# A change to a kernel

A Trainium2 kernel in Tile. Each change is traced through the code before it is run; then its result is given, and at the end why.

## The inputs

From the reference program:

~~~python
kernel_name = 'mk_conv_preact_d2_conv_nhwc192_2ff76a'
~~~

The reference program's inputs, by name, type and shape:

~~~text
x: float32 [4, 64, 64, 192]
L0_conv_in_proj_weight: float32 [768, 192]
L0_conv_out_proj_weight: float32 [192, 384]
L0_conv_x_proj_weight: float32 [4, 44, 384]
L0_conv_dt_projs_weight: float32 [4, 384, 12]
L0_conv_dt_projs_bias: float32 [4, 384]
L0_conv_A_logs: float32 [1536, 16]
L0_conv_Ds: float32 [1536]
L0_conv_out_norm_weight: float32 [384]
L0_conv_out_norm_bias: float32 [384]
L1_conv_W_in: float32 [192, 768]
L1_conv_conv_w: float32 [384, 1, 3, 3]
L1_conv_conv_b: float32 [384]
L1_conv_W_x: float32 [384, 44]
L1_conv_W_dt: float32 [12, 384]
L1_conv_b_dt: float32 [384]
L1_conv_A_log: float32 [384, 16]
L1_conv_D_param: float32 [384]
L1_conv_W_out: float32 [384, 192]
L1_conv_gamma: float32 [384]
L1_conv_beta: float32 [384]
~~~

## The kernel

This version passes the check below. Parts that the changes do not touch are left out, as marked.

~~~python
import math
from contextlib import ExitStack
import numpy as np
import concourse.bass as bass
import concourse.tile as tile
from concourse import mybir
from concourse._compat import with_exitstack
F32 = mybir.dt.float32
AF = mybir.ActivationFunctionType
ALU = mybir.AluOpType
NB, HW, CH = 4, 64, 192
L = HW * HW
DI, NS, DR, KD = 384, 16, 12, 4
ND = DI // 128
CB, NC2 = 96, 2
LC = 512
NCH = L // LC
NG = 2
NXD = DR + 2 * NS
NX = 64
NJ = LC // 128
LN_1E12 = math.log(1e12)
GN_EPS = 1e-5
ALL_ZERO = -105.0
def bc(ap, axis, n):
    ap = ap.unsqueeze(axis)
    shape = list(ap.shape)
    shape[axis] = n
    return ap.to_broadcast(shape)
class Layer:
    def __init__(self, tc, ctx, consts, second, w, scratch, alive=None):
        nc = tc.nc
        self.tc, self.second, self.w = tc, second, w
        self.alive = alive
        self.ident, self.group, self.onesm, self.one = consts
        self.xg_dram, self.bc_pool = scratch
        self.n_xp = 1 if second else KD
        wp = ctx.enter_context(tc.tile_pool(name=f"w{second:d}", bufs=1))
        def load(name, shape):
            t = wp.tile(shape, F32, name=f"{name}_{second:d}")
            nc.sync.dma_start(t, w[name])
            return t
        self.w_xp = load("w_xp", [128, ND, self.n_xp, NXD])
        self.w_dt = load("w_dt", [DR, self.n_xp, DI])
        self.b_dt = load("b_dt", [128, self.n_xp, ND])
        self.gamma = load("gamma", [128, ND])
        self.beta = load("beta", [128, ND])
        self.A = load("A_log", [128, self.n_xp, ND, NS])
        nc.scalar.activation(self.A, self.A, AF.Exp)
        nc.vector.tensor_scalar_mul(self.A, self.A, -1.0)
        if alive is not None:
            self.A_max = wp.tile([128, ND], F32, name="A_max")
            nc.vector.tensor_reduce(self.A_max, self.A[:, 0], mybir.AxisListType.X, ALU.max)
        d = load("D", [128, self.n_xp, ND])
        self.dsum = wp.tile([128, ND], F32, name=f"dsum_{second:d}")
        if second:
            self.cw = load("conv_w", [128, ND, 9])
            self.cb = load("conv_b", [128, ND])
            nc.vector.tensor_scalar_mul(self.dsum, d[:, 0, :], float(KD))
        else:
            nc.vector.tensor_add(self.dsum, d[:, 0, :], d[:, 1, :])
            nc.vector.tensor_add(self.dsum, self.dsum, d[:, 2, :])
            nc.vector.tensor_add(self.dsum, self.dsum, d[:, 3, :])
        self.ln_eps = wp.tile([128, 1], F32, name=f"ln_eps_{second:d}")
        nc.vector.memset(self.ln_eps, 1e-5 if second else 1e-6)
        self.gn_eps = wp.tile([128, 1], F32, name=f"gn_eps_{second:d}")
        nc.vector.memset(self.gn_eps, GN_EPS)
        self.ln_q = wp.tile([128, 1], F32, name=f"ln_q_{second:d}")
        nc.vector.memset(self.ln_q, LN_1E12)
    def run(self, src, dst):
        tc = self.tc
        with tc.tile_pool(name="u", bufs=1) as pu:
            self.u = pu.tile([128, ND, L], F32, name="u")
            self.project(src)
            with tc.tile_pool(name="y", bufs=1) as py:
                self.y = py.tile([128, ND, L], F32, name="y")
                self.scans()
                self.finish(src, dst)
    def project(self, src):
        nc, tc, second = self.tc.nc, self.tc, self.second
        with ExitStack() as ctx:
            pool = lambda name, bufs, **k: ctx.enter_context(tc.tile_pool(name=name, bufs=bufs, **k))
# ... lines 83 to 85 left out
            w_in = ps.tile([CB, NC2, 2 * DI], F32, name="w_in")
            nc.sync.dma_start(w_in, self.w["w_in"])
            xT = px.tile([CB, NC2, L], F32, name="xT")
            stats = ps.tile([CB, NC2, NCH, nc.vector.BN_STATS_DIM], F32, name="stats")
            for t in range(NCH):
                xl = pl.tile([128, LC // 128, CH], F32, name="xl")
                nc.sync.dma_start(xl, src[t * LC : (t + 1) * LC, :].rearrange("(j p) c -> p j c", p=128))
                for i in range(NC2):
                    tp = pt.tile([CB, LC], F32, name="tp")
# ... lines 95 to 98 left out
            mv = ps.tile([CB, NC2, 2], F32, name="mv")
            for i in range(NC2):
                nc.vector.bn_aggr(mv[:, i, :], stats[:, i].rearrange("p t s -> p (t s)"))
            g1 = pt.tile([CB, 2 * NC2], F32, name="g1", tag="tp")
            nc.tensor.matmul(g1, self.group, mv.rearrange("p i s -> p (i s)"), start=True, stop=True)
            gs = ps.tile([CB, NC2, 2], F32, name="gs")
            nc.vector.tensor_copy(gs.rearrange("p i s -> p (i s)"), g1)
            dm = ps.tile([CB, NC2], F32, name="dm")
            nc.vector.tensor_sub(dm, mv[:, :, 0], gs[:, :, 0])
            nc.vector.tensor_mul(dm, dm, dm)
            g2 = pt.tile([CB, NC2], F32, name="g2", tag="tp")
            nc.tensor.matmul(g2, self.group, dm, start=True, stop=True)
            rs = ps.tile([CB, NC2], F32, name="rs")
# ... lines 112 to 118 left out
            def in_proj(e, t):
                pp = pm.tile([128, LC], F32, name="pp")
                for i in range(NC2):
                    nc.tensor.matmul(
                        pp,
                        w_in[:, i, e * 128 : (e + 1) * 128],
                        xT[:, i, t * LC : (t + 1) * LC],
                        start=(i == 0),
                        stop=(i == NC2 - 1),
                    )
                return pp
            if second:
                pd, pc = pool("dg", 2), pool("pad", 2)
                rows = LC // HW
                for e in range(ND):
                    dg = pd.tile([128, 9, 128], F32, name="dg")
                    for tap in range(9):
                        nc.vector.tensor_scalar_mul(dg[:, tap, :], self.ident, self.cw[:, e, tap : tap + 1])
                    pad = pc.tile([128, HW + 2, HW + 2], F32, name="pad")
# ... lines 138 to 143 left out
                    for t in range(NCH):
                        cp = pm.tile([128, LC], F32, name="pp")
# ... lines 146 to 159 left out
            for t in range(NCH):
                zg = pl.tile([128, ND, LC], F32, name="zg", bufs=2)
# ... lines 162 to 164 left out
    def scans(self):
        nc, tc, second = self.tc.nc, self.tc, self.second
        with ExitStack() as ctx:
            pool = lambda name, bufs, **k: ctx.enter_context(tc.tile_pool(name=name, bufs=bufs, **k))
# ... lines 169 to 172 left out
            def view(t, k, c):
                if k % 2 == 0:
                    return t[..., c * LC : (c + 1) * LC].rearrange("... (a b) -> ... a b", b=HW)
                n = LC // HW
                order = "p d (h w) -> p d w h" if len(t.shape) == 3 else "p (h w) -> p w h"
                v = t.rearrange(order, w=HW)
                return v[:, :, c * n : (c + 1) * n, :] if len(t.shape) == 3 else v[:, c * n : (c + 1) * n, :]
            def fold(ap):
                return ap.rearrange("... (a b) -> ... a b", b=HW)
            def along(ap, k):
                return ap if k < 2 else ap[:, ::-1]
            def last(ap, k):
                return ap[..., LC - 1 : LC] if k < 2 else ap[..., 0:1]
            cum_before = {}
# ... lines 187 to 190 left out
            def prepare(k, c, first):
                ws = 0 if second else k
                xp = ps_x.tile([NXD, LC], F32, name="xp")
                for d in range(ND):
                    nc.tensor.matmul(
                        xp, self.w_xp[:, d, ws, :], view(self.u[:, d, :], k, c), start=(d == 0), stop=(d == ND - 1)
                    )
                xd = pv.tile([NXD, LC], F32, name="xd")
                nc.scalar.copy(xd, xp)
                rows = self.bc_pool.tile([2 * NS, LC], F32, name="rows")
                nc.sync.dma_start(rows, xd[DR:NXD, :])
                dt = pv.tile([128, ND, LC], F32, name="dt")
                e = pv.tile([128, ND, LC], F32, name="dtu")
                w = pv.tile([128, ND, LC], F32, name="cum", bufs=2 if second else 1)
                for d in range(ND):
                    dp = ps_d.tile([128, LC], F32, name="dp")
                    nc.tensor.matmul(
                        dp, self.w_dt[:, ws, d * 128 : (d + 1) * 128], xd[0:DR, :], start=True, stop=True
                    )
                    bias = self.b_dt[:, ws, d : d + 1]
                    nc.scalar.activation(dt[:, d, :], dp, AF.Relu, bias=bias)
                    nc.scalar.activation(e[:, d, :], dp, AF.Abs, bias=bias)
                nc.scalar.activation(e, e, AF.Exp, scale=-1.0)
                nc.scalar.activation(w, e, AF.Identity, bias=self.one)
                nc.vector.scalar_tensor_tensor(e, w, 1.0, e, ALU.subtract, ALU.subtract)
                nc.scalar.activation(w, w, AF.Ln)
                nc.vector.tensor_sub(w, w, e)
                nc.vector.tensor_add(dt, dt, w)
                dtu = e
                for d in range(ND):
                    nc.vector.tensor_mul(fold(dtu[:, d, :]), fold(dt[:, d, :]), view(self.u[:, d, :], k, c))
                if second:
                    cum = w
                    for d in range(ND):
                        nc.vector.tensor_tensor_scan(
                            along(cum[:, d, :], k),
                            self.one.to_broadcast([128, LC]),
                            along(dt[:, d, :], k),
                            0.0 if first else last(cum_before["cum"][:, d, :], k),
                            ALU.mult,
                            ALU.add,
                        )
                    cum_before["cum"] = cum
                    if short:
                        end = pv.tile([128, ND, 1], F32, name="end")
                        nc.vector.tensor_mul(end, last(cum, k), self.A_max.unsqueeze(2))
                        top = pv.tile([128, 1], F32, name="top")
                        nc.vector.tensor_reduce(
                            top, end.rearrange("p d o -> p (d o)"), mybir.AxisListType.X, ALU.max
                        )
                        nc.vector.tensor_max(self.alive, self.alive, top)
                return dt, dtu, w, rows
# ... lines 243 to 248 left out
            for at, (k, c, first) in enumerate(items):
                ws = 0 if second else k
                dt, dtu, cum, rows = ready
                yp = [ps_y.tile([128, LC], F32, name="yp") for _ in range(ND)]
                for g in range(NS // NG):
                    bct = pb.tile([128, NG, 2, LC], F32, name="bct")
# ... lines 255 to 258 left out
                    a = pw.tile([128, NG, ND, LC], F32, name="a")
                    x = pw.tile([128, NG, ND, LC], F32, name="x")
# ... lines 261 to 291 left out
                    carry[g] = pk.tile([128, NG, ND], F32, name=f"carry{g}")
# ... lines 293 to 313 left out
    def finish(self, src, dst):
        nc, tc = self.tc.nc, self.tc
        with ExitStack() as ctx:
            pool = lambda name, bufs, **k: ctx.enter_context(tc.tile_pool(name=name, bufs=bufs, **k))
            pl, pw = pool("fl", 2), pool("fw", 2)
            pm = pool("fm", 4, space=bass.MemoryType.PSUM)
            po = pool("fo", 4, space=bass.MemoryType.PSUM)
            nj = LC // 128
            w_out = ctx.enter_context(tc.tile_pool(name="fc", bufs=1)).tile([128, ND, CH], F32, name="w_out")
            nc.sync.dma_start(w_out, self.w["w_out"])
            for t in range(NCH):
                pos = lambda a: a[t * LC : (t + 1) * LC, :].rearrange("(j p) c -> p j c", p=128)
                zg = pl.tile([128, ND, LC], F32, name="zg")
                nc.sync.dma_start(zg, self.xg_dram[t])
                xl = pl.tile([128, nj, CH], F32, name="xl")
                nc.sync.dma_start(xl, pos(src))
                yt = self.y[:, :, t * LC : (t + 1) * LC]
                mean = pm.tile([128, LC], F32, name="mean", tag="m")
                for d in range(ND):
                    nc.tensor.matmul(mean, self.onesm, yt[:, d, :], start=(d == 0), stop=(d == ND - 1))
                dif = pw.tile([128, ND, LC], F32, name="dif")
                nc.vector.tensor_sub(dif, yt, bc(mean, 1, ND))
                sq = pw.tile([128, ND, LC], F32, name="sq")
                nc.scalar.activation(sq, dif, AF.Square)
                var = pm.tile([128, LC], F32, name="var", tag="m")
                for d in range(ND):
                    nc.tensor.matmul(var, self.onesm, sq[:, d, :], start=(d == 0), stop=(d == ND - 1))
                rs = pw.tile([128, LC], F32, name="rs")
                nc.scalar.activation(rs, var, AF.Sqrt, bias=self.ln_eps)
                nc.vector.reciprocal(rs, rs)
                nc.vector.tensor_mul(dif, dif, bc(rs, 1, ND))
                for d in range(ND):
                    nc.vector.tensor_scalar(
                        dif[:, d, :], dif[:, d, :], self.gamma[:, d : d + 1], self.beta[:, d : d + 1], ALU.mult, ALU.add
                    )
                nc.vector.tensor_mul(dif, dif, zg)
                ot = pw.tile([128, nj, CH], F32, name="ot")
                for j in range(nj):
                    op = po.tile([128, CH], F32, name="op")
                    for d in range(ND):
                        nc.tensor.matmul(
                            op,
                            dif[:, d, j * 128 : (j + 1) * 128],
                            w_out[:, d, :],
                            start=(d == 0),
                            stop=(d == ND - 1),
                        )
                    nc.vector.tensor_add(ot[:, j, :], op, xl[:, j, :])
                nc.sync.dma_start(pos(dst), ot)
class FirstLayer:
    def __init__(self, tc, ctx, consts, w, gate, bc_pool, dram):
        nc = tc.nc
        self.tc, self.w = tc, w
        self.ident, self.group, self.one = consts
        self.gate, self.bc_pool = gate, bc_pool
        self.uT_dram, self.y_dram = dram
        wp = ctx.enter_context(tc.tile_pool(name="wf", bufs=1))
        def load(name, shape):
            t = wp.tile(shape, F32, name=f"{name}_f")
            nc.sync.dma_start(t, w[name])
            return t
        self.w_xp = load("w_xq", [128, ND, KD, NX])
        self.w_dt = load("w_dtb", [DR + 1, KD, DI])
        self.gamma = load("gamma", [128, ND])
        self.beta = load("beta", [128, ND])
        self.A = load("A_log", [128, KD, ND, NS])
        nc.scalar.activation(self.A, self.A, AF.Exp)
        nc.vector.tensor_scalar_mul(self.A, self.A, -1.0)
        self.xbias = load("x_bias", [NX, 1])
        self.ln_eps = wp.tile([128, 1], F32, name="ln_eps_f")
        nc.vector.memset(self.ln_eps, 1e-6)
        self.gn_eps = wp.tile([128, 1], F32, name="gn_eps_f")
        nc.vector.memset(self.gn_eps, GN_EPS)
    def run(self, src, dst):
        with self.tc.tile_pool(name="u", bufs=1) as pu:
            self.u = pu.tile([128, ND, L], F32, name="u")
            self.project(src)
            self.scans()
        self.finish(src, dst)
    def project(self, src):
        nc, tc = self.tc.nc, self.tc
        with ExitStack() as ctx:
            pool = lambda name, bufs, **k: ctx.enter_context(tc.tile_pool(name=name, bufs=bufs, **k))
            px, pl, ps = pool("xT", 1), pool("ld", 3), pool("st", 1)
            pm = pool("pm", 4, space=bass.MemoryType.PSUM)
            pt = pool("pt", 2, space=bass.MemoryType.PSUM)
            pq = pool("pq", 2, space=bass.MemoryType.PSUM)
            w_in = ps.tile([CB, NC2, 2 * DI], F32, name="w_in")
            nc.sync.dma_start(w_in, self.w["w_in"])
            d4 = ps.tile([128, KD, DI], F32, name="d4")
            nc.sync.dma_start(d4, self.w["D_rows"].partition_broadcast(128))
            dsum = ps.tile([128, DI], F32, name="dsum")
# ... lines 406 to 408 left out
            xT = px.tile([CB, NC2, L], F32, name="xT")
            stats = ps.tile([CB, NC2, NCH, nc.vector.BN_STATS_DIM], F32, name="stats")
            for t in range(NCH):
                xl = pl.tile([128, LC // 128, CH], F32, name="xl")
                nc.sync.dma_start(xl, src[t * LC : (t + 1) * LC, :].rearrange("(j p) c -> p j c", p=128))
                for i in range(NC2):
                    tp = pt.tile([CB, LC], F32, name="tp")
                    for j in range(LC // 128):
                        nc.tensor.transpose(tp[:, j * 128 : (j + 1) * 128], xl[:, j, i * CB : (i + 1) * CB], self.ident)
                    nc.scalar.copy(xT[:, i, t * LC : (t + 1) * LC], tp)
                    nc.vector.bn_stats(stats[:, i, t, :], tp)
            mv = ps.tile([CB, NC2, 2], F32, name="mv")
            for i in range(NC2):
                nc.vector.bn_aggr(mv[:, i, :], stats[:, i].rearrange("p t s -> p (t s)"))
            g1 = pt.tile([CB, 2 * NC2], F32, name="g1", tag="tp")
            nc.tensor.matmul(g1, self.group, mv.rearrange("p i s -> p (i s)"), start=True, stop=True)
            gs = ps.tile([CB, NC2, 2], F32, name="gs")
            nc.vector.tensor_copy(gs.rearrange("p i s -> p (i s)"), g1)
            dm = ps.tile([CB, NC2], F32, name="dm")
            nc.vector.tensor_sub(dm, mv[:, :, 0], gs[:, :, 0])
            nc.vector.tensor_mul(dm, dm, dm)
            g2 = pt.tile([CB, NC2], F32, name="g2", tag="tp")
            nc.tensor.matmul(g2, self.group, dm, start=True, stop=True)
            rs = ps.tile([CB, NC2], F32, name="rs")
            nc.vector.tensor_add(rs, gs[:, :, 1], g2)
            nc.scalar.activation(rs, rs, AF.Sqrt, bias=self.gn_eps[:CB])
            nc.vector.reciprocal(rs, rs)
            for t in range(NCH):
                for i in range(NC2):
                    part = xT[:, i, t * LC : (t + 1) * LC]
                    nc.vector.tensor_scalar(part, part, gs[:, i, 0:1], rs[:, i : i + 1], ALU.subtract, ALU.mult)
            def in_proj(e, t):
                pp = pm.tile([128, LC], F32, name="pp")
                for i in range(NC2):
                    nc.tensor.matmul(
                        pp,
                        w_in[:, i, e * 128 : (e + 1) * 128],
                        xT[:, i, t * LC : (t + 1) * LC],
                        start=(i == 0),
                        stop=(i == NC2 - 1),
                    )
                return pp
            for t in range(NCH):
                for e in range(ND):
                    nc.scalar.copy(self.u[:, e, t * LC : (t + 1) * LC], in_proj(e, t))
                ut = pl.tile([128, NJ, DI], F32, name="ut", bufs=2)
                du = pl.tile([128, NJ, DI], F32, name="du", bufs=2)
                for j in range(NJ):
                    q = pq.tile([128, DI], F32, name="q")
                    for e in range(ND):
                        at = t * LC + j * 128
                        nc.tensor.transpose(q[:, e * 128 : (e + 1) * 128], self.u[:, e, at : at + 128], self.ident)
                    nc.scalar.copy(ut[:, j, :], q)
                    nc.vector.tensor_mul(du[:, j, :], q, dsum)
                rows = lambda a: a[t * LC : (t + 1) * LC, :].rearrange("(j p) e -> p j e", p=128)
                nc.sync.dma_start(rows(self.uT_dram), ut)
                nc.sync.dma_start(rows(self.y_dram), du)
            for t in range(NCH):
                zg = pl.tile([128, ND, LC], F32, name="zg", bufs=2)
# ... lines 468 to 470 left out
    def scans(self):
        nc, tc = self.tc.nc, self.tc
        with ExitStack() as ctx:
            pool = lambda name, bufs, **k: ctx.enter_context(tc.tile_pool(name=name, bufs=bufs, **k))
            p1, p2, p3, p4 = pool("b1", 1), pool("b2", 2), pool("b3", 3), pool("b4", 4)
            pk = pool("ca", 2)
            ps_y = pool("psy", 1, space=bass.MemoryType.PSUM)
            ps_x = pool("psx", 3, space=bass.MemoryType.PSUM)
            ps_m = pool("psm", 2, space=bass.MemoryType.PSUM)
            ident = self.ident
            n8 = LC // HW
            def view(t, k, c):
                if k % 2 == 0:
                    return t[:, c * LC : (c + 1) * LC].rearrange("p (a b) -> p a b", b=HW)
                return t.rearrange("p (h w) -> p w h", w=HW)[:, c * n8 : (c + 1) * n8, :]
            def along(ap, k):
                return ap if k < 2 else ap[:, ::-1]
            def last(ap, k):
                return ap[..., LC - 1 : LC] if k < 2 else ap[..., 0:1]
            def rows(tile_, dram, k, c):
                if k % 2 == 0:
                    return [(tile_, dram[c * LC : (c + 1) * LC, :].rearrange("(j p) e -> p j e", p=128))]
                v = dram.rearrange("(h w) e -> w h e", w=HW)[c * n8 : (c + 1) * n8]
                v = v.rearrange("(j s) h e -> s h j e", s=2)
                return [(tile_[s * HW : (s + 1) * HW], v[s]) for s in range(2)]
            def load(name, dram, k, c):
                t = p1.tile([128, NJ, DI], F32, name=name)
                for to, of in rows(t, dram, k, c):
                    nc.sync.dma_start(to, of)
                return t
            class Item:
                def __init__(self, k, c):
                    self.k, self.c = k, c
                    self.yold = None
                    self.first = c == (0 if k < 2 else NCH - 1)
                def project(self, d):
                    if d == 0:
                        self.xp = ps_m.tile([NX, LC], F32, name="xp", tag="m")
                    u = view(self_u[:, d, :], self.k, self.c)
                    nc.tensor.matmul(self.xp, w_xp[:, d, self.k, :], u, start=(d == 0), stop=(d == ND - 1))
                def rows_out(self):
                    self.xd = p2.tile([NX, LC], F32, name="xd")
                    nc.vector.tensor_scalar(self.xd, self.xp, xbias, None, ALU.add)
                    self.rows = bc_pool.tile([NS, LC], F32, name="rows")
                    nc.sync.dma_start(self.rows, self.xd[48:64, :])
                    self.uT = load("uT", uT_dram, self.k, self.c)
                    bp = ps_m.tile([128, NJ, NS], F32, name="bp", tag="m")
                    for j in range(NJ):
                        nc.tensor.transpose(bp[:, j, :], self.xd[32:48, j * 128 : (j + 1) * 128], ident[32:48, 32:48])
                    self.bT = p2.tile([128, NJ, NS], F32, name="bT")
                    nc.vector.tensor_copy(self.bT, bp)
                def dt_rows(self, d):
                    dp = ps_m.tile([128, LC], F32, name="dp", tag="m")
                    w = w_dt[:, self.k, d * 128 : (d + 1) * 128]
                    nc.tensor.matmul(dp, w, self.xd[0 : DR + 1, :], start=True, stop=True)
                    return dp
                def absolute(self, d):
                    if d == 0:
                        self.e = p1.tile([128, ND, LC], F32, name="e")
                    nc.scalar.activation(self.e[:, d, :], self.dt_rows(d), AF.Abs)
                def exp(self):
                    nc.scalar.activation(self.e, self.e, AF.Exp, scale=-1.0)
                def plus(self):
                    self.wl = p1.tile([128, ND, LC], F32, name="wl")
                    self.dt = p2.tile([128, ND, LC], F32, name="dt")
                    nc.gpsimd.tensor_scalar(self.wl, self.e, 1.0, 1.0, ALU.add, ALU.mult)
                    nc.gpsimd.tensor_scalar(self.dt, self.wl, -1.0, 1.0, ALU.add, ALU.mult)
                def log(self):
                    nc.scalar.activation(self.wl, self.wl, AF.Ln)
                    nc.gpsimd.tensor_tensor(self.e, self.e, self.dt, ALU.subtract)
                def total(self):
                    nc.gpsimd.tensor_tensor(self.e, self.e, self.wl, ALU.add)
                def delta(self, d):
                    dp = self.dt_rows(d)
                    nc.vector.scalar_tensor_tensor(self.dt[:, d, :], dp, 0.0, self.e[:, d, :], ALU.max, ALU.add)
                def turn(self, b):
                    if b == 0:
                        self.dtuT = p2.tile([128, NJ * DI], F32, name="dtuT")
                    tp = ps_m.tile([128, LC], F32, name="tp", tag="m")
                    for i in range(NJ):
                        j, d = divmod(b * NJ + i, ND)
                        nc.tensor.transpose(
                            tp[:, i * 128 : (i + 1) * 128], self.dt[:, d, j * 128 : (j + 1) * 128], ident
                        )
                    part = slice(b * LC, (b + 1) * LC)
                    nc.vector.tensor_mul(self.dtuT[:, part], tp, self.uT.rearrange("p j e -> p (j e)")[:, part])
                def steps(self):
                    s = lambda f, *a: (lambda: f(*a))
                    return {
                        0: [s(self.project, 0), s(self.project, 1)],
                        1: [s(self.project, 2), self.rows_out],
                        3: [s(self.absolute, 0)],
                        4: [s(self.absolute, 1), s(self.absolute, 2)],
                        5: [self.exp],
                        6: [self.plus],
                        7: [self.log],
                        8: [self.total],
                        9: [s(self.delta, 0)],
                        10: [s(self.delta, 1), s(self.delta, 2)],
                        11: [s(self.turn, 0)],
                        12: [s(self.turn, 1)],
                        13: [s(self.turn, 2)],
                    }
            self_u, w_xp, w_dt, xbias = self.u, self.w_xp, self.w_dt, self.xbias
            bc_pool, uT_dram = self.bc_pool, self.uT_dram
            items = []
            for k in (0, 1):
                for i in range(NCH):
                    pair = [Item(k, i), Item(k + 2, NCH - 1 - i)]
                    items += pair if i < NCH // 2 else pair[::-1]
            nxt = {id(p): q for p, q in zip(items, items[1:])}
            flat = [(it, n) for it in items for n in range(NS)]
            N = len(flat)
            carry, xTs, xs, as_, hs, cs = {}, {}, {}, {}, {}, {}
            def b_product(g):
                it, n = flat[g]
                xTs[g] = p3.tile([128, NJ, DI], F32, name="xT")
                for j in range(NJ):
                    nc.scalar.mul(xTs[g][:, j, :], it.dtuT[:, j * DI : (j + 1) * DI], it.bT[:, j, n : n + 1])
            def c_rows(g):
                it, n = flat[g]
                cs[g] = p3.tile([128, 2, LC], F32, name="bct")
                nc.sync.dma_start(cs[g], it.rows[n : n + 2, :].partition_broadcast(128))
            def decay(g):
                it, n = flat[g]
                as_[g] = p3.tile([128, ND, LC], F32, name="a")
                for d in range(ND):
                    scale = self.A[:, it.k, d, n : n + 1]
                    nc.scalar.activation(as_[g][:, d, :], it.dt[:, d, :], AF.Exp, scale=scale)
            def turn_x(g, d):
                xs[g, d] = ps_x.tile([128, LC], F32, name="x")
                for j in range(NJ):
                    nc.tensor.transpose(
                        xs[g, d][:, j * 128 : (j + 1) * 128], xTs[g][:, j, d * 128 : (d + 1) * 128], ident
                    )
            def scan(g, d):
                it, n = flat[g]
                if d == 0:
                    hs[g] = p4.tile([128, ND, LC], F32, name="h")
                nc.vector.tensor_tensor_scan(
                    along(hs[g][:, d, :], it.k),
                    along(as_[g][:, d, :], it.k),
                    along(xs.pop((g, d)), it.k),
                    0.0 if it.first else carry[it.k, n][:, d : d + 1],
                    ALU.mult,
                    ALU.add,
                )
            def c_product(g):
                it, n = flat[g]
                kept = carry[it.k, n] = pk.tile([128, ND], F32, name=f"carry{it.k // 2}_{n}")
                nc.gpsimd.tensor_copy(kept.unsqueeze(2), last(hs[g], it.k))
                nc.gpsimd.tensor_tensor(hs[g], hs[g], bc(cs[g - n % 2][:, n % 2, :], 1, ND), ALU.mult)
            def start_y(it, b):
                if b == 0:
                    it.yp = [ps_y.tile([128, LC], F32, name=f"yp{i}") for i in range(ND)]
                yo = it.yold.rearrange("p j e -> p (j e)")[:, b * LC : (b + 1) * LC]
                nc.tensor.matmul(it.yp[b], ident, yo, start=True, stop=False, skip_group_check=True)
            def add_y(g, b):
                it, n = flat[g]
                for i in range(NJ):
                    j, d = divmod(b * NJ + i, ND)
                    nc.tensor.matmul(
                        it.yp[b][:, i * 128 : (i + 1) * 128],
                        hs[g][:, d, j * 128 : (j + 1) * 128],
                        ident,
                        start=False,
                        stop=n == NS - 1,
                        is_transpose=True,
                        skip_group_check=True,
                    )
            def end_y(it, b):
                if b == 0:
                    it.yt = p1.tile([128, NJ, DI], F32, name="yt")
                nc.vector.tensor_copy(it.yt.rearrange("p j e -> p (j e)")[:, b * LC : (b + 1) * LC], it.yp[b])
                if b == ND - 1:
                    for of, to in rows(it.yt, self.y_dram, it.k, it.c):
                        nc.sync.dma_start(to, of)
            with tc.manual_schedule(engines={nc.tensor.engine, nc.scalar.engine, nc.vector.engine, nc.gpsimd.engine}):
                tc.keep_in_program_order(nc.scalar.preload_act_table_set("natural_log_exp_and_others"))
                todo = items[0].steps()
                for n in sorted(todo):
                    for f in todo[n]:
                        f()
                items[0].yold = load("yold", self.y_dram, items[0].k, items[0].c)
                c_rows(0)
                b_product(0)
                b_product(1)
# ... lines 658 to 660 left out
                late = []
                for g in range(N + 3):
                    it, n = flat[g] if g < N else (None, g - N)
                    before = flat[g - 4][0] if g >= 4 and n < 4 else None
                    if g < N and n == 0:
                        todo = nxt[id(it)].steps() if id(it) in nxt else {}
                    if g + 2 < N and (g + 2) % 2 == 0:
                        c_rows(g + 2)
                    if g + 2 < N:
                        b_product(g + 2)
                    if g + 1 < N:
                        decay(g + 1)
                    adds = []
                    if n == 3 and it is not None:
                        adds = [lambda b=b: start_y(it, b) for b in range(ND)]
                    ready = [x for x in late if x <= g - 2 and (n != 2 or flat[x][0] is not it)][:2]
                    for x in ready:
                        adds += [lambda b=b, x=x: add_y(x, b) for b in range(ND)]
                        late.remove(x)
                    share = -(-len(adds) // ND)
                    for d in range(ND):
                        if g < N:
                            scan(g, d)
                        if n == 2 and before is not None:
                            end_y(before, d)
                        if g + 1 < N:
                            turn_x(g + 1, d)
                        for f in adds[d * share : (d + 1) * share]:
                            f()
                    if g < N:
                        c_product(g)
                        late.append(g)
                        for f in todo.pop(n, []):
                            f()
                        q = nxt.get(id(it))
                        if n == 5 and q is not None and q.k % 2 == it.k % 2:
                            q.yold = load("yold", self.y_dram, q.k, q.c)
                        elif n == 2 and it.yold is None:
                            it.yold = load("yold", self.y_dram, it.k, it.c)
    def finish(self, src, dst):
        nc, tc = self.tc.nc, self.tc
        with ExitStack() as ctx:
            pool = lambda name, bufs, **k: ctx.enter_context(tc.tile_pool(name=name, bufs=bufs, **k))
            pl, pw = pool("fl", 3), pool("fw", 2)
            pm = pool("fm", 4, space=bass.MemoryType.PSUM)
            po = pool("fo", 4, space=bass.MemoryType.PSUM)
            w_out = ctx.enter_context(tc.tile_pool(name="fc", bufs=1)).tile([128, ND, CH], F32, name="w_out")
            nc.sync.dma_start(w_out, self.w["w_out"])
            for t in range(NCH):
                pos = lambda a: a[t * LC : (t + 1) * LC, :].rearrange("(j p) c -> p j c", p=128)
                yt = pl.tile([128, NJ, DI], F32, name="yt")
                nc.sync.dma_start(yt, pos(self.y_dram))
                zg = pl.tile([128, ND, LC], F32, name="zg")
                nc.sync.dma_start(zg, self.gate[t])
                xl = pl.tile([128, NJ, CH], F32, name="xl")
                nc.sync.dma_start(xl, pos(src))
                st = pw.tile([128, NJ, nc.vector.BN_STATS_DIM], F32, name="st")
                mv = pw.tile([128, NJ, 2], F32, name="mv")
                for j in range(NJ):
                    nc.vector.bn_stats(st[:, j, :], yt[:, j, :])
                    nc.vector.bn_aggr(mv[:, j, :], st[:, j, :])
                rs = pw.tile([128, NJ], F32, name="rs")
                nc.scalar.activation(rs, mv[:, :, 1], AF.Sqrt, bias=self.ln_eps)
                nc.vector.reciprocal(rs, rs)
                for j in range(NJ):
                    nc.vector.tensor_scalar(
                        yt[:, j, :], yt[:, j, :], mv[:, j, 0:1], rs[:, j : j + 1], ALU.subtract, ALU.mult
                    )
                v = pw.tile([128, ND, LC], F32, name="v")
                for d in range(ND):
                    vp = pm.tile([128, LC], F32, name="vp")
                    for j in range(NJ):
                        nc.tensor.transpose(
                            vp[:, j * 128 : (j + 1) * 128], yt[:, j, d * 128 : (d + 1) * 128], self.ident
                        )
                    nc.scalar.activation(
                        v[:, d, :], vp, AF.Identity, bias=self.beta[:, d : d + 1], scale=self.gamma[:, d : d + 1]
                    )
                nc.vector.tensor_mul(v, v, zg)
                ot = pw.tile([128, NJ, CH], F32, name="ot")
                for j in range(NJ):
                    op = po.tile([128, CH], F32, name="op")
                    for d in range(ND):
                        nc.tensor.matmul(
                            op, v[:, d, j * 128 : (j + 1) * 128], w_out[:, d, :], start=(d == 0), stop=(d == ND - 1)
                        )
                    nc.vector.tensor_add(ot[:, j, :], op, xl[:, j, :])
                nc.sync.dma_start(pos(dst), ot)
@with_exitstack
def two_layer_vmamba(ctx: ExitStack, tc, x, out, ident, group, w0, w1):
    nc = tc.nc
    cp = ctx.enter_context(tc.tile_pool(name="const", bufs=1))
    dr = ctx.enter_context(tc.tile_pool(name="dram", bufs=1, space=bass.MemoryType.DRAM))
    bc_pool = ctx.enter_context(tc.tile_pool(name="rows", bufs=3, space=bass.MemoryType.DRAM))
    ident_t = cp.tile([128, 128], F32, name="ident")
    nc.sync.dma_start(ident_t, ident)
    group_t = cp.tile([CB, CB], F32, name="group")
    nc.sync.dma_start(group_t, group)
    onesm = cp.tile([128, 128], F32, name="onesm")
    nc.vector.memset(onesm, 1.0 / DI)
    one = cp.tile([128, 1], F32, name="one")
    nc.vector.memset(one, 1.0)
    mid = [dr.tile([L, CH], F32, name=f"mid{b}") for b in range(NB)]
    gate = dr.tile([NCH, 128, ND, LC], F32, name="gate")
    consts = (ident_t, group_t, onesm, one)
    with ExitStack() as c0:
        uT = dr.tile([L, DI], F32, name="uT")
        y = dr.tile([L, DI], F32, name="y")
        layer = FirstLayer(tc, c0, (ident_t, group_t, one), w0, gate, bc_pool, (uT, y))
        for b in range(NB):
            layer.run(x[b], mid[b])
    alive = cp.tile([128, 1], F32, name="alive")
    nc.vector.memset(alive, -3.0e38)
    with ExitStack() as c1:
        layer = Layer(tc, c1, consts, True, w1, (gate, bc_pool), alive)
        for b in range(NB):
            layer.run(mid[b], out[b])
    flag = cp.tile([1, 1], mybir.dt.int32, name="flag")
    with tc.tile_pool(name="alive", bufs=1, space=bass.MemoryType.PSUM) as pa:
        row = pa.tile([1, 128], F32, name="row")
        nc.tensor.transpose(row, alive, ident_t)
        top = cp.tile([1, 1], F32, name="top_all")
        nc.vector.tensor_reduce(top, row, mybir.AxisListType.X, ALU.max)
        nc.vector.tensor_scalar(top, top, ALL_ZERO, None, ALU.is_gt)
        nc.vector.tensor_copy(flag, top)
    more = nc.values_load(flag, min_val=0, max_val=1, skip_runtime_bounds_check_because="it is 0 or 1")
    with tc.If(more > 0):
        with ExitStack() as c2:
            layer = Layer(tc, c2, consts, True, w1, (gate, bc_pool))
            for b in range(NB):
                layer.run(mid[b], out[b])
def _arrays(i):
    c = lambda a: np.ascontiguousarray(a)
    a = {name: np.asarray(v) for name, v in i.items()}
    order = list(range(DR)) + [DR + t * NS + n for n in range(NS) for t in range(2)]
    chan = lambda v: c(v.reshape(ND, 128).T)
    def layer(p, w_in, xp, w_dt, b_dt, a_log, d, w_out, gamma, beta):
        k = xp.shape[0]
        return {
            f"{p}w_in": c(w_in.reshape(NC2, CB, 2 * DI).transpose(1, 0, 2)),
            f"{p}w_xp": c(xp[:, order, :].reshape(k, NXD, ND, 128).transpose(3, 2, 0, 1)),
            f"{p}w_dt": c(w_dt.transpose(2, 0, 1)),
            f"{p}b_dt": c(b_dt.reshape(k, ND, 128).transpose(2, 0, 1)),
            f"{p}A_log": c(a_log.reshape(k, ND, 128, NS).transpose(2, 0, 1, 3)),
            f"{p}D": c(d.reshape(k, ND, 128).transpose(2, 0, 1)),
            f"{p}w_out": c(w_out.reshape(ND, 128, CH).transpose(1, 0, 2)),
            f"{p}gamma": chan(gamma),
            f"{p}beta": chan(beta),
        }
    f, s = (lambda n: a["L0_conv_" + n]), (lambda n: a["L1_conv_" + n])
    r = {
        "x": c(a["x"].reshape(NB, L, CH)),
        "ident": np.eye(128, dtype=np.float32),
        "group": np.kron(np.eye(CB // 6), np.full((6, 6), 1 / 6)).astype(np.float32),
    }
# ... lines 816 to 819 left out
    r |= layer(
        "w1_", s("W_in"), s("W_x").T[None], s("W_dt").T[None], s("b_dt")[None],
        s("A_log"), s("D_param"), s("W_out"), s("gamma"), s("beta"),
    )
# ... lines 824 to 837 left out
def kernel(**inputs):
# ... lines 839 to 842 left out
    aps = {
        n[3:]: nc.dram_tensor(n, v.shape, mybir.dt.from_np(v.dtype), kind="ExternalInput").ap()
        for n, v in arrays.items()
    }
    out = nc.dram_tensor("out_0", (NB, L, CH), F32, kind="ExternalOutput").ap()
# ... lines 848 to 853 left out
~~~

## The check

Each version is built for the chip and then run in the instruction-level simulator with its race detector on. The run must end, and the outputs must be finite and agree with the reference within bounds. A version can fail by a data race, a semaphore race, a deadlock, NaN or inf, wrong values, a read of memory that it has not written, or a refusal by the build. The simulator fills memory that was never written with NaN and refuses most reads of bytes that still belong to an earlier tile. Tile gives a tile its slot at its first write; tiles of one tag take their slots in the order in which the code first writes them, while other ready work may be reordered; a deadlock over slots is found when the kernel is built.

## Change 1, to the kernel above

~~~diff
--- before.py
+++ after.py
@@ -472,7 +472,7 @@
         nc, tc = self.tc.nc, self.tc
         with ExitStack() as ctx:
             pool = lambda name, bufs, **k: ctx.enter_context(tc.tile_pool(name=name, bufs=bufs, **k))
-            p1, p2, p3, p4 = pool("b1", 1), pool("b2", 2), pool("b3", 3), pool("b4", 4)
+            p1, p2, p3, p5 = pool("b1", 1), pool("b2", 2), pool("b3", 3), pool("b5", 5)
             pk = pool("ca", 2)
             ps_y = pool("psy", 1, space=bass.MemoryType.PSUM)
             ps_x = pool("psx", 3, space=bass.MemoryType.PSUM)
@@ -502,6 +502,7 @@
                 def __init__(self, k, c):
                     self.k, self.c = k, c
                     self.yold = None
+                    self.dp = [None] * ND
                     self.first = c == (0 if k < 2 else NCH - 1)
                 def project(self, d):
                     if d == 0:
@@ -513,64 +514,71 @@
                     nc.vector.tensor_scalar(self.xd, self.xp, xbias, None, ALU.add)
                     self.rows = bc_pool.tile([NS, LC], F32, name="rows")
                     nc.sync.dma_start(self.rows, self.xd[48:64, :])
-                    self.uT = load("uT", uT_dram, self.k, self.c)
-                    bp = ps_m.tile([128, NJ, NS], F32, name="bp", tag="m")
+                def turn_b(self):
+                    self.bp = ps_m.tile([128, NJ, NS], F32, name="bp", tag="m")
                     for j in range(NJ):
-                        nc.tensor.transpose(bp[:, j, :], self.xd[32:48, j * 128 : (j + 1) * 128], ident[32:48, 32:48])
-                    self.bT = p2.tile([128, NJ, NS], F32, name="bT")
-                    nc.vector.tensor_copy(self.bT, bp)
+                        part = self.xd[32:48, j * 128 : (j + 1) * 128]
+                        nc.tensor.transpose(self.bp[:, j, :], part, ident[32:48, 32:48])
+                def keep_b(self):
+                    self.bT = p3.tile([128, NJ, NS], F32, name="bT")
+                    nc.vector.tensor_copy(self.bT, self.bp)
                 def dt_rows(self, d):
-                    dp = ps_m.tile([128, LC], F32, name="dp", tag="m")
+                    self.dp[d] = ps_m.tile([128, LC], F32, name="dp", tag="m")
                     w = w_dt[:, self.k, d * 128 : (d + 1) * 128]
-                    nc.tensor.matmul(dp, w, self.xd[0 : DR + 1, :], start=True, stop=True)
-                    return dp
+                    nc.tensor.matmul(self.dp[d], w, self.xd[0 : DR + 1, :], start=True, stop=True)
                 def absolute(self, d):
                     if d == 0:
                         self.e = p1.tile([128, ND, LC], F32, name="e")
-                    nc.scalar.activation(self.e[:, d, :], self.dt_rows(d), AF.Abs)
+                    nc.scalar.activation(self.e[:, d, :], self.dp[d], AF.Abs)
                 def exp(self):
                     nc.scalar.activation(self.e, self.e, AF.Exp, scale=-1.0)
                 def plus(self):
                     self.wl = p1.tile([128, ND, LC], F32, name="wl")
+                    nc.gpsimd.tensor_scalar(self.wl, self.e, 1.0, 1.0, ALU.add, ALU.mult)
+                def minus(self):
                     self.dt = p2.tile([128, ND, LC], F32, name="dt")
-                    nc.gpsimd.tensor_scalar(self.wl, self.e, 1.0, 1.0, ALU.add, ALU.mult)
                     nc.gpsimd.tensor_scalar(self.dt, self.wl, -1.0, 1.0, ALU.add, ALU.mult)
                 def log(self):
                     nc.scalar.activation(self.wl, self.wl, AF.Ln)
+                def rest(self):
                     nc.gpsimd.tensor_tensor(self.e, self.e, self.dt, ALU.subtract)
                 def total(self):
                     nc.gpsimd.tensor_tensor(self.e, self.e, self.wl, ALU.add)
                 def delta(self, d):
-                    dp = self.dt_rows(d)
-                    nc.vector.scalar_tensor_tensor(self.dt[:, d, :], dp, 0.0, self.e[:, d, :], ALU.max, ALU.add)
+                    nc.vector.scalar_tensor_tensor(
+                        self.dt[:, d, :], self.dp[d], 0.0, self.e[:, d, :], ALU.max, ALU.add
+                    )
+                def load_u(self):
+                    self.uT = load("uT", uT_dram, self.k, self.c)
                 def turn(self, b):
                     if b == 0:
+                        self.tp = [None] * ND
                         self.dtuT = p2.tile([128, NJ * DI], F32, name="dtuT")
-                    tp = ps_m.tile([128, LC], F32, name="tp", tag="m")
+                    self.tp[b] = ps_m.tile([128, LC], F32, name="tp", tag="m")
                     for i in range(NJ):
                         j, d = divmod(b * NJ + i, ND)
                         nc.tensor.transpose(
-                            tp[:, i * 128 : (i + 1) * 128], self.dt[:, d, j * 128 : (j + 1) * 128], ident
+                            self.tp[b][:, i * 128 : (i + 1) * 128], self.dt[:, d, j * 128 : (j + 1) * 128], ident
                         )
+                def times_u(self, b):
                     part = slice(b * LC, (b + 1) * LC)
-                    nc.vector.tensor_mul(self.dtuT[:, part], tp, self.uT.rearrange("p j e -> p (j e)")[:, part])
+                    nc.vector.tensor_mul(
+                        self.dtuT[:, part], self.tp[b], self.uT.rearrange("p j e -> p (j e)")[:, part]
+                    )
                 def steps(self):
                     s = lambda f, *a: (lambda: f(*a))
-                    return {
-                        0: [s(self.project, 0), s(self.project, 1)],
-                        1: [s(self.project, 2), self.rows_out],
-                        3: [s(self.absolute, 0)],
-                        4: [s(self.absolute, 1), s(self.absolute, 2)],
-                        5: [self.exp],
-                        6: [self.plus],
-                        7: [self.log],
-                        8: [self.total],
-                        9: [s(self.delta, 0)],
-                        10: [s(self.delta, 1), s(self.delta, 2)],
-                        11: [s(self.turn, 0)],
-                        12: [s(self.turn, 1)],
-                        13: [s(self.turn, 2)],
-                    }
+                    r = [(2, d, "pe", s(self.project, d)) for d in range(ND)]
+                    r += [(2, 3, "dve", self.rows_out), (2, 3, "pe", self.turn_b), (2, 4, "dve", self.keep_b)]
+                    for d in range(ND):
+                        r += [(2, 9 + d, "pe", s(self.dt_rows, d)), (2, 10 + d, "act", s(self.absolute, d))]
+                    r += [(2, 13, "act", self.exp), (2, 14, "pool", self.plus), (2, 14, "pool", self.load_u)]
+                    r += [(2, 15, "pool", self.minus), (1, 0, "act", self.log)]
+                    r += [(1, 1, "pool", self.rest), (1, 4, "pool", self.total)]
+                    for d in range(ND):
+                        r += [(1, 6 + d, "pe", s(self.dt_rows, d)), (1, 7 + d, "dve", s(self.delta, d))]
+                    for b in range(ND):
+                        r += [(1, 10 + b, "pe", s(self.turn, b)), (1, 11 + b, "dve", s(self.times_u, b))]
+                    return r
             self_u, w_xp, w_dt, xbias = self.u, self.w_xp, self.w_dt, self.xbias
             bc_pool, uT_dram = self.bc_pool, self.uT_dram
             items = []
@@ -578,7 +586,6 @@
                 for i in range(NCH):
                     pair = [Item(k, i), Item(k + 2, NCH - 1 - i)]
                     items += pair if i < NCH // 2 else pair[::-1]
-            nxt = {id(p): q for p, q in zip(items, items[1:])}
             flat = [(it, n) for it in items for n in range(NS)]
             N = len(flat)
             carry, xTs, xs, as_, hs, cs = {}, {}, {}, {}, {}, {}
@@ -606,7 +613,7 @@
             def scan(g, d):
                 it, n = flat[g]
                 if d == 0:
-                    hs[g] = p4.tile([128, ND, LC], F32, name="h")
+                    hs[g] = p5.tile([128, ND, LC], F32, name="h")
                 nc.vector.tensor_tensor_scan(
                     along(hs[g][:, d, :], it.k),
                     along(as_[g][:, d, :], it.k),
@@ -615,10 +622,11 @@
                     ALU.mult,
                     ALU.add,
                 )
+                if d == ND - 1:
+                    kept = carry[it.k, n] = pk.tile([128, ND], F32, name=f"carry{it.k // 2}_{n}")
+                    nc.vector.tensor_reduce(kept, last(hs[g], it.k), mybir.AxisListType.X, ALU.max)
             def c_product(g):
                 it, n = flat[g]
-                kept = carry[it.k, n] = pk.tile([128, ND], F32, name=f"carry{it.k // 2}_{n}")
-                nc.gpsimd.tensor_copy(kept.unsqueeze(2), last(hs[g], it.k))
                 nc.gpsimd.tensor_tensor(hs[g], hs[g], bc(cs[g - n % 2][:, n % 2, :], 1, ND), ALU.mult)
             def start_y(it, b):
                 if b == 0:
@@ -647,10 +655,17 @@
                         nc.sync.dma_start(to, of)
             with tc.manual_schedule(engines={nc.tensor.engine, nc.scalar.engine, nc.vector.engine, nc.gpsimd.engine}):
                 tc.keep_in_program_order(nc.scalar.preload_act_table_set("natural_log_exp_and_others"))
-                todo = items[0].steps()
-                for n in sorted(todo):
-                    for f in todo[n]:
-                        f()
+                plan = {}
+                for i, it in enumerate(items):
+                    for ahead, n, engine, f in it.steps():
+                        if i < ahead:
+                            f()
+                        else:
+                            plan.setdefault((i - ahead) * NS + n, []).append((engine, f))
+                def prepare(g, engine):
+                    for e, f in plan.get(g, []):
+                        if e == engine:
+                            f()
                 items[0].yold = load("yold", self.y_dram, items[0].k, items[0].c)
                 c_rows(0)
                 b_product(0)
@@ -658,45 +673,48 @@
                 decay(0)
                 for d in range(ND):
                     turn_x(0, d)
+                LAG = 3
                 late = []
-                for g in range(N + 3):
-                    it, n = flat[g] if g < N else (None, g - N)
-                    before = flat[g - 4][0] if g >= 4 and n < 4 else None
-                    if g < N and n == 0:
-                        todo = nxt[id(it)].steps() if id(it) in nxt else {}
-                    if g + 2 < N and (g + 2) % 2 == 0:
-                        c_rows(g + 2)
+                for g in range(N + LAG + 1):
+                    i, n = divmod(g, NS)
+                    it = items[i] if g < N else None
+                    before = items[i - 1] if i > 0 else None
+                    prepare(g, "act")
                     if g + 2 < N:
+                        if g % 2 == 0:
+                            c_rows(g + 2)
                         b_product(g + 2)
                     if g + 1 < N:
                         decay(g + 1)
-                    adds = []
-                    if n == 3 and it is not None:
-                        adds = [lambda b=b: start_y(it, b) for b in range(ND)]
-                    ready = [x for x in late if x <= g - 2 and (n != 2 or flat[x][0] is not it)][:2]
-                    for x in ready:
-                        adds += [lambda b=b, x=x: add_y(x, b) for b in range(ND)]
+                    adds = [[] for _ in range(ND)]
+                    if n == LAG and it is not None:
+                        for b in range(ND):
+                            adds[b].append((start_y, it, b))
+                    for x in [x for x in late if x <= g - LAG and (n > LAG or x // NS < i)][:2]:
+                        for b in range(ND):
+                            adds[b].append((add_y, x, b))
                         late.remove(x)
-                    share = -(-len(adds) // ND)
                     for d in range(ND):
                         if g < N:
                             scan(g, d)
-                        if n == 2 and before is not None:
-                            end_y(before, d)
+                        if d == 0:
+                            prepare(g, "dve")
+                        if before is not None and (n, d) in ((LAG - 1, 1), (LAG - 1, 2), (LAG, 0)):
+                            end_y(before, (n - LAG + 1) * ND + d - 1)
+                            if (n, d) == (LAG, 0) and it is not None and it.yold is None:
+                                it.yold = load("yold", self.y_dram, it.k, it.c)
                         if g + 1 < N:
                             turn_x(g + 1, d)
-                        for f in adds[d * share : (d + 1) * share]:
-                            f()
+                        for f, *a in adds[d]:
+                            f(*a)
                     if g < N:
+                        prepare(g, "pe")
                         c_product(g)
                         late.append(g)
-                        for f in todo.pop(n, []):
-                            f()
-                        q = nxt.get(id(it))
-                        if n == 5 and q is not None and q.k % 2 == it.k % 2:
+                        prepare(g, "pool")
+                        if n == 5 and i + 1 < len(items) and items[i + 1].k % 2 == it.k % 2:
+                            q = items[i + 1]
                             q.yold = load("yold", self.y_dram, q.k, q.c)
-                        elif n == 2 and it.yold is None:
-                            it.yold = load("yold", self.y_dram, it.k, it.c)
     def finish(self, src, dst):
         nc, tc = self.tc.nc, self.tc
         with ExitStack() as ctx:
~~~

### Trace

1. The hunks, in order.
- Pools: `p4` (4 slots) becomes `p5` (5 slots), used for `h`.
- `Item.__init__`: adds `self.dp`.
- Item methods: `rows_out` loses the `uT` load and the B transposes. These become `load_u`, `turn_b` and `keep_b`, with `bT` moved to `p3`. `dt_rows` stores `self.dp[d]`, `plus`/`minus` and `log`/`rest` are split, and `turn` is split into `turn` and `times_u`.
- `steps` becomes a list of (ahead, n, engine, f), with work up to two items ahead.
- `nxt` is removed.
- `scan` now writes `carry` by a Vector `tensor_reduce`; the Pool copy leaves `c_product`.
- Main loop: `plan`/`prepare`, `LAG = 3`, new places for `add_y`, `start_y`, `end_y` and the `yold` loads.

2. Space. PSUM: `psy` 3 names x 1, `psx` 3, `psm` 2, 8 banks as before. SBUF per partition: `u` 49152; `b1` (uT, yold, e, wl, yt) 30720; `b2` (xd 4096, dt 12288, dtuT 12288) 28672; `b3` (xT 18432, bct 12288, a 18432, bT 768) 49920; `h` 5 x 6144 = 30720; carries about 2048; weights and constants about 11.7 KB. The sum is near 203000 against about 212992, a margin of about 10 KB. It fits.

3. Names. Are `p4`, `nxt` or `todo` still read? `p4` served only `h`, and `hs[g] = p5.tile(...)` replaces it; the loop that used the other two is replaced whole. `load_u` calls the enclosing `load`, since a method does not see class attributes by bare name.

4. Prologue. For item 0, `i < ahead` holds for both phases, so the list runs in order: project x3, rows_out, turn_b, keep_b, dt_rows/absolute x3, exp, plus, load_u, minus, log, rest, total, dt_rows/delta x3, turn/times_u x3. Each value is written before its reader. Item 1 runs only its ahead-2 part; its ahead-1 part goes to plan[0..13]. Item 2 starts at plan[0]. `b_product(0)` and `decay(0)` use item 0, which is complete.

5. Arithmetic. `wl = e+1`, `dt = wl-1`, `wl = ln wl`, `e = e-dt`, `e = e+wl`: the same operations. `minus` of item i+1 is at n=15 of span i-1, and `log` at n=0 of span i overwrites `wl` afterwards; Tile carries the write-after-read.

6. Tag `m`, two banks, during span i:
- n=0: `xp`(i+2), read at n=3 by `rows_out`; then `bp`, read at n=4.
- n=6,7,8: `dp`(i+1), read at 7,8,9 on Vector before that trip's PE work.
- n=9: `dp0`(i+2), read by `absolute` at n=10.
- n=10: `tp0`(i+1), then `dp1`(i+2), in that order because items enter `plan` in rising order.
- n=11: both were read in the act and dve parts before PE makes `tp1` and `dp2`.
- n=12: `tp2`, read at 13.

Never more than two are live, and every release precedes the third write in program order. No slot cycle arises here. `self.dp[d]` serves both phases, but each is consumed before rebinding.

7. SBUF slots with two items in preparation:
- `e` (1): e(i+1) last read by `delta` 2 at n=9; e(i+2) written at n=10.
- `wl` (1): read by `total` at n=4, rewritten at n=14.
- `uT` (1): read at n=13, reloaded at n=14 by `load_u`.
- `dt` (2): dt(i) last read by `decay(g+1)` at n=14; dt(i+2) written by `minus` at n=15.
- `dtuT` (2): dtuT(i+1) written at n=11 while dtuT(i) is live until `b_product(g+2)` at n=13; dtuT(i-1) is finished.
- `xd` (2): xd(i+2) at n=3, with xd(i+1) needed at n=6..8; xd(i) ended in span i-1.
- `bT` (3): items i, i+1, i+2 live at n=4, exactly three.
- DRAM `rows` (3): rows(i) is read until `c_rows(g+2)` at n=12; rows(i+2) is written at n=3. Three live.

8. Does `h` exceed five slots? At n=15, x up to 12 is added. At n=0,1,2 come 13,14,15 through `x // NS < i`. At n=3 nothing is eligible. At n=4, `scan(g, 0)` makes h4 while h0..h3 wait: five live. The adds of x=0 and x=1 follow in that trip; at n=5 scan sees h2..h5. The first span behaves alike. Four slots would not have served; five do.

9. Accumulation order. At n=2, `add_y(x=15, b)` is in `adds[b]` at d=b. `end_y(before,0)` is at d=1, `end_y(...,1)` at d=2, and at (3,0) b = 1*3+0-1 = 2. Each follows its last add. `start_y(it,0)` comes in `adds[0]` at n=3 after that `end_y`; yp1 and yp2 were evacuated by then. The first real add is at n=4, after all starts.

10. `yold`. Item 0's is loaded before the loop. For same parity it loads at n=5, after `start_y` at n=3 consumed the single slot. Position 8, (k+2,3), rereads chunk 3 of position 6; its load is at n=5 of span 7, while that store is emitted at n=3. At position 16 parity changes: the load stands at (3,0) after `end_y(before, 2)` and before `adds[0]` runs, so `it.yold` is set.

11. Carry. At d=0,1,2 scan reads the old `carry[it.k, n]`, then rebinds it after d=2. `last(hs[g], k)` is [128,3,1], reduced along X into [128,3]: a maximum over one element, exact. All operands are SBUF fp32. Is the same-engine read of fresh `h` safe? The Trainium skill's Vector engine page warns that DRAIN does not protect this; Tile tracks the RAW pair and inserts the wait. `c_product`'s in-place Pool multiply is ordered after the reduce as a write-after-read.

12. Tail. There are 32 items and N=512. g=512,513,514 add 509,510,511; g=514 and 515 make `end_y` for items[31]. `range(N + LAG + 1)` ends at 515. `it` is None there and each use is guarded.

13. Weighing. No fault was met. The riskiest accesses are the fifth `h` at n=4, closed by `pool("b5", 5)` with x=15 already added at n=2, and the one-element reduce, whose shapes match the form used for `A_max`. Scheduler behaviour on the sync queue remains unseen, but the data and slot waits traced above point backward in program order. The expected result is a pass.

Verdict before the run: it passes the check (chance of passing: 88 in 100).

### Result

The version passed the check. It also gave the right result on a Trainium2 chip.

## Why change 1 passed

A near version deadlocked:

~~~text
DeadlockException: Deadlock detected!
Tile uT_1575 (needed by I-1576, InstDMACopy from kernel.py::499) is waiting for a slot of tag 'uT' (without tag= or offset=, a tile's tag is its name) of pool 'b1' (bufs=1); all of that tag's slots are held by uT_846.
Tile bT_1045 (needed by I-1046, InstTensorCopy from kernel.py::524) is waiting for a slot of tag 'bT' (without tag= or offset=, a tile's tag is its name) of pool 'b2' (bufs=2); all of that tag's slots are held by bT_768, bT_831.
[cut]
~~~

From that version to this one:

~~~diff
--- before.py
+++ after.py
@@ -521,5 +521,5 @@
                         nc.tensor.transpose(self.bp[:, j, :], part, ident[32:48, 32:48])
                 def keep_b(self):
-                    self.bT = p2.tile([128, NJ, NS], F32, name="bT")
+                    self.bT = p3.tile([128, NJ, NS], F32, name="bT")
                     nc.vector.tensor_copy(self.bT, self.bp)
                 def dt_rows(self, d):
~~~

The change prepares two items ahead, and `bT` is one of the tags left with no spare slot. At n=4 of item i, `keep_b` writes the tile of item i+2. Item i+1's tile already exists, and item i's is still read by `b_product(g + 2)` until n=13. That makes three live tiles, and `self.bT = p3.tile(...)` gives three slots.

The near version took this tile from `p2`. Its message says that `bT_1045` waits while `bT_768` and `bT_831` hold both slots; these are likely items 2, 0 and 1. The likely cycle runs as follows. The copy into `bT` stands on Vector ahead of later scans, because `manual_schedule` keeps the code's order. Item 0's remaining `nc.scalar.mul` reads must finish before a slot frees. They need `xT` slots, which the transposes in `turn_x` release. Those transposes need `x` banks, which the scans behind the blocked copy release.

The `uT_1575` line is likely a consequence: `uT_846` is read by `times_u`, also behind that copy.

The rule that decides the case comes from the message and the code: at each first write under a fixed program order, a tag needs one slot for the new tile and one for every earlier tile whose remaining reads depend on that write or on work behind it.

The trace in hindsight. The forecast was right. Step 7 decided it: it counted `bT` for items i, i+1 and i+2 at n=4, "exactly three", against the three slots of `p3`. The near version's message confirms that two are too few. The recount agrees on the 8 PSUM banks, about 203000 bytes of SBUF, five live `h` tiles at n=4, three DRAM `rows` tiles, N=512 and a last g of 515. The passing build settles step 13's doubt about the scheduler and the sync queue for this version. Step 8's claim that four `h` slots "would not have served" is not run.

To carry over. To carry over: when a software pipeline under a fixed program order starts preparing items further ahead, count for each tag the earlier tiles still to be used at the point of the next first write, add one for the new tile, and compare with the tag's `bufs` (the tile's own `bufs=` if it passes one, else its pool's), small tiles such as `bT` included.
